# A change to a kernel

A Trainium2 kernel in Tile for eight cores. Each change is traced through the code before it is run; then its result is given, and at the end why.

## The inputs

From the reference program:

~~~python
kernel_name = 'mk_decoder_postln_d1_seqx_r8_d47cce'
~~~

The reference program's inputs, by name, type and shape, before any split over the cores:

~~~text
x: bfloat16 [16, 128, 256]
ctx_512: bfloat16 [16, 128, 64]
L0_xattn_Wq: bfloat16 [256, 256]
L0_xattn_Wkv_expand: bfloat16 [512, 64]
L0_xattn_Wout: bfloat16 [256, 256]
L0_ffn_gate_w: bfloat16 [256, 32]
L0_ffn_w_gate: bfloat16 [32, 256, 96]
L0_ffn_w_up: bfloat16 [32, 256, 96]
L0_ffn_w_down: bfloat16 [32, 96, 256]
~~~

## The kernel

This version passes the check below. Lines that stand in the diff are not repeated here, as marked.

~~~python
import ml_dtypes
import numpy as np
import concourse.bass as bass
from concourse import mybir
BF = mybir.dt.bfloat16
F32 = mybir.dt.float32
ALU = mybir.AluOpType
ACTF = mybir.ActivationFunctionType
AX = mybir.AxisListType
PSUM = bass.MemoryType.PSUM
EPS = 1e-5
def input_shard_spec():
    return {
        "x": (("core_a", "core_b", "hbm"), None, None),
        "ctx_512": (("core_a", "core_b", "hbm"), None, None),
    }
# ... lines 17 to 276 stand in the diff
                        pq[:, oc, :],
                        wqT[:, ic, oc * 128 : oc * 128 + 128],
                        x1T[:, ic, :],
# ... lines 280 to 303 stand in the diff
                        s3[:, h, :], kb[b][:, oc, h0 + h, :], qT[:, oc, :], start=False, stop=False
# ... lines 305 to 460 stand in the diff
~~~

## The check

Each version is built for the chip and then run in the instruction-level simulator with its race detector on. The run must end, and the outputs must be finite and agree with the reference within bounds. A version can fail by a data race, a semaphore race, a deadlock, NaN or inf, wrong values, a read of memory that it has not written, or a refusal by the build. The simulator fills memory that was never written with NaN and refuses most reads of bytes that still belong to an earlier tile. Tile gives a tile its slot at its first write; tiles of one tag take their slots in the order in which the code first writes them, while other ready work may be reordered; a deadlock over slots is found when the kernel is built.

## Change 1, to the kernel above

~~~diff
--- before.py
+++ after.py
@@ -17,260 +17,272 @@
 def _token_of_partition():
     p = np.arange(128)
     return (p // 64) * 64 + 2 * (p % 32) + (p // 32) % 2
+def _pack(parts):
+    off, cols, n = {}, [], 0
+    for k, v in parts.items():
+        off[k] = (n, v.shape[1])
+        n += v.shape[1]
+        cols.append(v)
+    return np.concatenate(cols, 1).astype(ml_dtypes.bfloat16), off
 def _constants():
     tok = _token_of_partition()
     p = np.arange(128)
-    parts = {}
-    parts["ident"] = np.eye(128)
-    parts["causal"] = np.where(p[None, :] > tok[:, None], -1e30, 0.0)
-    tri = np.zeros((128, 129))
-    tri[:, :128] = tok[:, None] < tok[None, :]
-    tri[:, 128] = 1.0
-    parts["tri"] = tri
-    sel = np.zeros((128, 16, 128))
-    for h in range(16):
-        sel[h, h] = 1.0
-    parts["sel"] = sel.reshape(128, -1)
-    eb = np.zeros((128, 8, 4, 32))
-    for e in range(32):
-        eb[e, e // 4, e % 4] = 1.0
-    parts["eb"] = eb.reshape(128, -1)
     hm = (p[:, None] // 16 == np.arange(8)[None, :]).astype(float)
     xbm = np.zeros((128, 2, 4, 32))
     for par in range(2):
         for m in range(4):
             xbm[:, par, m, :] = hm[:, 2 * m + par][:, None]
-    parts["xbm"] = xbm.reshape(128, -1)
     vbm = np.zeros((128, 2, 2, 4, 2, 16))
     for par in range(2):
         for m in range(4):
             vbm[32 * m : 32 * m + 32, par, :, m, par, :] = 1.0
-    parts["vbm"] = vbm.reshape(128, -1)
-    parts["vone"] = (p[:, None] // 32 == np.arange(4)[None, :]).astype(float)
-    off, cols = {}, []
-    n = 0
-    for k, v in parts.items():
-        off[k] = (n, v.shape[1])
-        n += v.shape[1]
-        cols.append(v)
-    return np.concatenate(cols, 1).astype(ml_dtypes.bfloat16), off, hm.astype(np.float32)
+    tri = np.zeros((128, 129))
+    tri[:, :128] = tok[:, None] < tok[None, :]
+    tri[:, 128] = 1.0
+    first = {"ident": np.eye(128), "xbm": xbm.reshape(128, -1)}
+    second = {
+        "vbm": vbm.reshape(128, -1),
+        "vone": (p[:, None] // 32 == np.arange(4)[None, :]).astype(float),
+        "causal": np.where(p[None, :] > tok[:, None], -1e30, 0.0),
+        "tri": tri,
+    }
+    sel = np.zeros((32, 16, 128))
+    for h in range(16):
+        sel[h, h] = 1.0
+    eb = np.zeros((32, 8, 4, 32))
+    for e in range(32):
+        eb[e, e // 4, e % 4] = 1.0
+    third = {"sel": sel.reshape(32, -1), "eb": eb.reshape(32, -1)}
+    return [_pack(q) for q in (first, second, third)], hm.astype(np.float32)
 def kernel(tc, ins, outs):
     nc = tc.nc
     out = outs[0]
     x, ctx = ins["x"], ins["ctx_512"]
     wq, wkv, wo = ins["L0_xattn_Wq"], ins["L0_xattn_Wkv_expand"], ins["L0_xattn_Wout"]
     gw, wgate, wup, wdown = (ins["L0_ffn_" + k] for k in ("gate_w", "w_gate", "w_up", "w_down"))
-    cnp, coff, hm_np = _constants()
-    cdram = nc.inline_tensor(cnp, name="cpack")
+    ENG = mybir.EngineType
+    packs, hm_np = _constants()
+    cdram = [nc.inline_tensor(p, name=f"cpack{i}") for i, (p, _) in enumerate(packs)]
     hdram = nc.inline_tensor(hm_np, name="hpack")
     pref = np.zeros((8, 2, 16), np.float32)
     for r in range(8):
         for b in range(2):
             pref[r, b, : 2 * r + b] = 1.0
     pdram = nc.inline_tensor(pref.reshape(8, 32), name="ppack")
-    pid = nc.sync.partition_id()
     with (
         tc.sbuf_pool(name="const", bufs=1) as cp,
-        tc.sbuf_pool(name="work", bufs=2) as wp,
-        tc.psum_pool(name="ps", bufs=8) as pp,
+        tc.psum_pool(name="ps", bufs=1) as pp,
     ):
-        def ps(shape, dtype=F32, name="ps"):
-            return pp.tile(shape, dtype, tag="bank", name=name)
-        xb = [cp.tile([128, 256], BF, name=f"xb{b}") for b in range(2)]
-        xv = [cp.tile([128, 4, 256], BF, name=f"xv{b}") for b in range(2)]
-        for b in range(2):
+        uid = [0]
+        def bank(k, shape, dtype=F32):
+            uid[0] += 1
+            return pp.tile(shape, dtype, name=f"ps{uid[0]}", offset=2048 * k)
+        def sb(shape, dtype, name):
+            return cp.tile(shape, dtype, name=name)
+        xb = [sb([128, 256], BF, f"xb{b}") for b in range(2)]
+        cpk = [sb(list(p.shape), BF, f"cpk{i}") for i, (p, _) in enumerate(packs)]
+        def load_x(b):
             for s in range(2):
                 v = x[b, s * 64 : s * 64 + 64, :].rearrange("(i par) c -> par i c", par=2)
-                for par in range(2):
-                    g = 2 * s + par
-                    nc.sync.dma_start(out=xb[b][g * 32 : g * 32 + 32, :], in_=v[par])
-        cpk = cp.tile([128, cnp.shape[1]], BF, name="cpk")
-        nc.scalar.dma_start(out=cpk[:], in_=cdram[:, :])
-        hm = cp.tile([128, 8], F32, name="hm")
-        nc.scalar.dma_start(out=hm[:], in_=hdram[:, :])
-        ctxs = cp.tile([128, 2, 64], BF, name="ctxs")
+                nc.sync.dma_start(out=xb[b][s * 64 : s * 64 + 64, :], in_=v)
+        load_x(0)
+        nc.scalar.dma_start(out=cpk[0][:], in_=cdram[0][:, :])
+        load_x(1)
+        ctxs = sb([128, 2, 64], BF, "ctxs")
         nc.scalar.dma_start(out=ctxs[:], in_=ctx[:, :, :].rearrange("b s c -> s b c"))
-        wkvn = cp.tile([128, 4, 2, 64], BF, name="wkvn")
-        for d in range(2):
-            nc.scalar.dma_start(out=wkvn[:, :, d, :], in_=wkv[:, :].rearrange("(a p) c -> p a c", p=128))
-        for b in range(2):
+        xv = [sb([128, 4, 256], BF, f"xv{b}") for b in range(2)]
+        def load_xv(b):
             v = x[b].rearrange("(s j par) c -> j s (par c)", s=2, par=2)
             for m in range(4):
                 nc.sync.dma_start(
                     out=xv[b][m * 32 : m * 32 + 32, :, :].rearrange("j (s p) c -> j s (p c)", s=2), in_=v
                 )
-        wqn = cp.tile([128, 2, 256], BF, name="wqn")
-        nc.scalar.dma_start(out=wqn[:], in_=wq[:, :].rearrange("(a p) c -> p a c", p=128))
-        won = cp.tile([128, 2, 256], BF, name="won")
-        nc.scalar.dma_start(out=won[:], in_=wo[:, :].rearrange("(a p) c -> p a c", p=128))
-        gws = cp.tile([128, 2, 32], BF, name="gws")
-        nc.scalar.dma_start(out=gws[:], in_=gw[:, :].rearrange("(p c) e -> p c e", c=2))
-        prf = cp.tile([32, 2, 16], F32, name="prf")
-        nc.sync.dma_start(
+        wkvn = sb([128, 4, 64], BF, "wkvn")
+        nc.scalar.dma_start(out=wkvn[:], in_=wkv[:, :].rearrange("(a p) c -> p a c", p=128))
+        load_xv(0)
+        nc.sync.dma_start(out=cpk[1][:], in_=cdram[1][:, :])
+        wqn = sb([128, 2, 256], BF, "wqn")
+        nc.sync.dma_start(out=wqn[:], in_=wq[:, :].rearrange("(a p) c -> p a c", p=128))
+        load_xv(1)
+        nc.sync.dma_start(out=cpk[2][:], in_=cdram[2][:, :])
+        hm = sb([128, 8], F32, "hm")
+        nc.gpsimd.dma_start(out=hm[:], in_=hdram[:, :])
+        won = sb([128, 2, 256], BF, "won")
+        nc.sync.dma_start(out=won[:], in_=wo[:, :].rearrange("(a p) c -> p a c", p=128))
+        gws = sb([128, 2, 32], BF, "gws")
+        nc.sync.dma_start(out=gws[:], in_=gw[:, :].rearrange("(p c) e -> p c e", c=2))
+        pid = nc.gpsimd.partition_id()
+        prf = sb([32, 2, 16], F32, "prf")
+        nc.gpsimd.dma_start(
             out=prf[:].rearrange("e b t -> e (b t)"),
             in_=pdram[bass.ds(pid, 1), :].to_broadcast([32, 32]),
         )
-        wgs = cp.tile([128, 2, 3072], BF, name="wgs")
-        wus = cp.tile([128, 2, 3072], BF, name="wus")
-        wds = cp.tile([128, 8, 3, 256], BF, name="wds")
-        for q in range(4):
-            e0 = q * 8
+        wgs = sb([128, 2, 3072], BF, "wgs")
+        wus = sb([128, 2, 3072], BF, "wus")
+        wds = sb([128, 8, 3, 256], BF, "wds")
+        for q in range(2):
+            e0 = q * 16
             for ws, wd in ((wgs, wgate), (wus, wup)):
                 for c in range(2):
                     nc.sync.dma_start(
-                        out=ws[:, c, e0 * 96 : e0 * 96 + 768].rearrange("p (e i) -> p e i", i=96),
-                        in_=wd[e0 : e0 + 8].rearrange("e (p c) i -> c p e i", c=2)[c],
+                        out=ws[:, c, e0 * 96 : e0 * 96 + 1536].rearrange("p (e i) -> p e i", i=96),
+                        in_=wd[e0 : e0 + 16].rearrange("e (p c) i -> c p e i", c=2)[c],
                     )
         nc.sync.dma_start(
             out=wds[:].rearrange("p t k h -> p t (k h)"),
             in_=wdown[:, :, :].rearrange("e i h -> (e i h)").rearrange("(t p f) -> p t f", t=8, p=128),
         )
-        def C(name, p=128):
-            o, w = coff[name]
-            return cpk[:p, o : o + w]
-        ident = C("ident")
-        causal = C("causal")
+        def C(i, name, p=128):
+            o, w = packs[i][1][name]
+            return cpk[i][:p, o : o + w]
+        ident = C(0, "ident")
+        causal = C(1, "causal")
         identb = ident.unsqueeze(1).to_broadcast([128, 4, 128])
         causalb = causal.unsqueeze(1).to_broadcast([128, 4, 128])
-        mhalf = cp.tile([128, 1], F32, name="mhalf")
+        xbm = C(0, "xbm").rearrange("p (r m i) -> p r m i", r=2, m=4)
+        vbm = C(1, "vbm").rearrange("p (r c f) -> p r c f", r=2, c=2)
+        sel = C(2, "sel", 16).rearrange("p (h k) -> p h k", h=16)
+        eb = C(2, "eb", 32).rearrange("e (t f) -> e t f", t=8)
+        mhalf = sb([128, 1], F32, "mhalf")
         nc.gpsimd.memset(mhalf[:], -0.5)
-        p0 = ps([128, 128], BF)
-        nc.tensor.transpose(p0[:], ctxs[:].rearrange("s b c -> s (b c)"), ident)
-        ctxT = cp.tile([128, 128], BF, name="ctxT")
-        nc.vector.tensor_copy(ctxT[:], p0[:])
-        p1 = ps([128, 4, 128], BF)
-        for a in range(4):
-            nc.tensor.transpose(p1[:, a, :], wkvn[:, a].rearrange("p d c -> p (d c)"), ident)
-        wkvT = cp.tile([128, 512], BF, name="wkvT")
-        nc.vector.tensor_copy(wkvT[:], p1[:].rearrange("p a f -> p (a f)"))
-        def transposed_weight(wn, name):
-            wt = cp.tile([128, 2, 256], BF, name=name)
-            for ic in range(2):
-                pt = ps([128, 256], BF)
-                for oc in range(2):
-                    nc.tensor.transpose(
-                        pt[:, oc * 128 : oc * 128 + 128], wn[:, oc, ic * 128 : ic * 128 + 128], ident
-                    )
-                nc.scalar.copy(wt[:, ic, :], pt[:])
-            return wt
-        kb, vaug = [], []
-        for b in range(2):
-            r = slice(b * 64, b * 64 + 64)
-            kt = wp.tile([128, 2, 128], BF, name="kt")
-            pk = ps([128, 2, 128])
-            for oc in range(2):
-                nc.tensor.matmul(
-                    pk[:, oc, :], wkvT[r, oc * 128 : oc * 128 + 128], ctxT[r, :], start=True, stop=True
-                )
-            nc.scalar.copy(kt[:], pk[:])
-            kbt = cp.tile([128, 2, 8, 128], BF, name=f"kb{b}")
-            for h in range(8):
-                nc.gpsimd.tensor_scalar(kbt[:, :, h, :], kt[:], hm[:, h : h + 1], None, ALU.mult)
-            kb.append(kbt)
-            pv = ps([128, 256])
-            nc.tensor.matmul(pv[:], ctxT[r, :], wkvT[r, 256:512], start=True, stop=True)
-            va = cp.tile([128, 16, 17], BF, name=f"va{b}")
-            nc.gpsimd.memset(va[:, :, 16:17], 1.0)
-            nc.scalar.copy(va[:, :, 0:16], pv[:].rearrange("p (h c) -> p h c", h=16))
-            vaug.append(va)
-        wqT = transposed_weight(wqn, "wqT")
-        woT = transposed_weight(won, "woT")
-        vbm = C("vbm").rearrange("p (r f) -> p r f", r=2)
-        vb = []
-        for b in range(2):
-            t = cp.tile([128, 4, 2, 132], BF, name=f"vb{b}")
-            for g in range(4):
-                for c in range(2):
-                    nc.gpsimd.tensor_tensor(
-                        t[:, g, c, 0:128],
-                        xv[b][:, g, c * 128 : c * 128 + 128],
-                        vbm[:, g % 2, c * 128 : c * 128 + 128],
-                        ALU.mult,
-                    )
-                    nc.gpsimd.tensor_copy(t[:, g, c, 128:132], C("vone"))
-            vb.append(t)
         def layernorm(z, o, tag):
-            st = wp.tile([128, 6], F32, name="st" + tag)
+            st = sb([128, 6], F32, "st" + tag)
             nc.vector.bn_stats(st[:], z)
-            ag = wp.tile([128, 2], F32, name="ag" + tag)
+            ag = sb([128, 2], F32, "ag" + tag)
             nc.vector.bn_aggr(ag[:], st[:])
-            ve = wp.tile([128, 1], F32, name="ve" + tag)
-            nc.gpsimd.tensor_scalar(ve[:], ag[:, 1:2], EPS, None, ALU.add)
-            rs = wp.tile([128, 1], F32, name="rs" + tag)
+            ve = sb([128, 1], F32, "ve" + tag)
+            nc.vector.tensor_scalar(ve[:], ag[:, 1:2], EPS, None, ALU.add)
+            rs = sb([128, 1], F32, "rs" + tag)
             nc.gpsimd.tensor_tensor(rs[:], ve[:], mhalf[:], ALU.pow)
             nc.vector.tensor_scalar(o, z, ag[:, 0:1], rs[:], ALU.subtract, ALU.mult)
-        x2T = cp.tile([128, 2, 256], BF, name="x2T")
-        x2n, wt_sb, msel, pos = [], [], [], []
-        cnt = cp.tile([32, 2], F32, name="cnt")
-        for b in range(2):
-            pxt = ps([128, 2, 128], BF)
+        x1n = [None, None]
+        def self_attention(b):
+            k0 = 3 * b
+            pxt = bank(k0, [128, 2, 128], BF)
             for c in range(2):
                 nc.tensor.transpose(pxt[:, c, :], xb[b][:, c * 128 : c * 128 + 128], ident)
-            xT = wp.tile([128, 2, 128], BF, name="xT")
+            xT = sb([128, 2, 128], BF, f"xT{b}")
             nc.scalar.copy(xT[:], pxt[:])
-            xB = wp.tile([128, 2, 4, 4, 32], BF, name="xB")
-            xbm = C("xbm").rearrange("p (r m i) -> p r m i", r=2, m=4)
-            for c in range(2):
-                for g in range(4):
-                    nc.vector.tensor_tensor(
-                        xB[:, c, g],
-                        xT[:, c, g * 32 : g * 32 + 32].unsqueeze(1).to_broadcast([128, 4, 32]),
-                        xbm[:, g % 2],
-                        ALU.mult,
-                    )
-            s1 = ps([128, 8, 32])
+            xB = sb([128, 2, 2, 2, 4, 32], BF, f"xB{b}")
+            xTv = xT[:].rearrange("p c (s r i) -> p (c s) r i", s=2, r=2)
+            xBv = xB[:].rearrange("p c s r m i -> p (c s) r m i")
+            for par in range(2):
+                nc.vector.tensor_tensor(
+                    xBv[:, :, par],
+                    xTv[:, :, par, :].unsqueeze(2).to_broadcast([128, 4, 4, 32]),
+                    xbm[:, par].unsqueeze(1).to_broadcast([128, 4, 4, 32]),
+                    ALU.mult,
+                )
+            s1 = bank(k0 + 1, [128, 8, 32])
             for c in range(2):
                 for g in range(4):
                     nc.tensor.matmul(
                         s1[g * 32 : g * 32 + 32, c * 4 : c * 4 + 4, :].rearrange("p m j -> p (m j)"),
                         xT[:, c, g * 32 : g * 32 + 32],
-                        xB[:, c, g].rearrange("p m i -> p (m i)"),
+                        xB[:, c, g // 2, g % 2].rearrange("p m i -> p (m i)"),
                         start=True,
                         stop=True,
                     )
-            m1 = wp.tile([128, 8], F32, name="m1")
+            m1 = sb([128, 8], F32, f"m1{b}")
             nc.vector.tensor_reduce(m1[:], s1[:], AX.X, ALU.max)
-            s1s = wp.tile([128, 8, 32], F32, name="s1s")
+            s1s = sb([128, 8, 32], F32, f"s1s{b}")
             nc.vector.tensor_tensor(
                 s1s[:], s1[:], m1[:].unsqueeze(2).to_broadcast([128, 8, 32]), ALU.subtract
             )
-            p1t = wp.tile([128, 256], BF, name="p1t")
+            p1t = sb([128, 256], BF, f"p1t{b}")
             nc.scalar.activation(p1t[:], s1s[:].rearrange("p m j -> p (m j)"), ACTF.Exp, scale=0.25)
-            ppt = ps([128, 2, 128], BF)
+            vb = sb([128, 4, 2, 132], BF, f"vb{b}")
+            for par in range(2):
+                nc.vector.tensor_tensor(
+                    vb[:, par::2, :, 0:128],
+                    xv[b][:, par::2, :].rearrange("p s (c f) -> p s c f", c=2),
+                    vbm[:, par].unsqueeze(1).to_broadcast([128, 2, 2, 128]),
+                    ALU.mult,
+                )
+            nc.vector.tensor_copy(
+                vb[:, :, :, 128:132].rearrange("p g c f -> p (g c) f"),
+                C(1, "vone").unsqueeze(1).to_broadcast([128, 8, 4]),
+            )
+            ppt = bank(k0 + 2, [128, 2, 128], BF)
             for c in range(2):
                 nc.tensor.transpose(ppt[:, c, :], p1t[:, c * 128 : c * 128 + 128], ident)
-            pT = wp.tile([128, 2, 128], BF, name="pT")
+            pT = sb([128, 2, 128], BF, f"pT{b}")
             nc.scalar.copy(pT[:], ppt[:])
-            o1 = ps([128, 2, 132])
+            o1 = bank(k0, [128, 2, 132])
             for c in range(2):
                 for g in range(4):
                     nc.tensor.matmul(
                         o1[g * 32 : g * 32 + 32, c, :],
                         pT[:, c, g * 32 : g * 32 + 32],
-                        vb[b][:, g, c, :],
+                        vb[:, g, c, :],
                         start=True,
                         stop=True,
                     )
-            r1 = wp.tile([128, 2, 4], F32, name="r1")
+            r1 = sb([128, 2, 4], F32, f"r1{b}")
             nc.vector.reciprocal(r1[:], o1[:, :, 128:132])
-            a1 = wp.tile([128, 2, 4, 32], F32, name="a1")
-            for c in range(2):
-                nc.vector.tensor_tensor(
-                    a1[:, c],
-                    o1[:, c, 0:128].rearrange("p (m f) -> p m f", m=4),
-                    r1[:, c].unsqueeze(2).to_broadcast([128, 4, 32]),
-                    ALU.mult,
-                )
-            z1 = wp.tile([128, 256], F32, name="z1")
+            a1 = sb([128, 2, 4, 32], F32, f"a1{b}")
+            nc.vector.tensor_tensor(
+                a1[:],
+                o1[:, :, 0:128].rearrange("p c (m f) -> p c m f", m=4),
+                r1[:].unsqueeze(3).to_broadcast([128, 2, 4, 32]),
+                ALU.mult,
+            )
+            z1 = sb([128, 256], F32, f"z1{b}")
             nc.vector.tensor_tensor(z1[:], a1[:].rearrange("p c m f -> p (c m f)"), xb[b][:], ALU.add)
-            x1n = wp.tile([128, 256], BF, name="x1n")
-            layernorm(z1[:], x1n[:], "1")
-            px1 = ps([128, 2, 128], BF)
-            for c in range(2):
-                nc.tensor.transpose(px1[:, c, :], x1n[:, c * 128 : c * 128 + 128], ident)
-            x1T = wp.tile([128, 2, 128], BF, name="x1T")
+            x1n[b] = sb([128, 256], BF, f"x1n{b}")
+            layernorm(z1[:], x1n[b][:], f"1{b}")
+        kb = [sb([128, 2, 8, 128], BF, f"kb{b}") for b in range(2)]
+        vaug = [sb([128, 16, 17], BF, f"va{b}") for b in range(2)]
+        for b in range(2):
+            nc.gpsimd.memset(vaug[b][:, :, 16:17], 1.0)
+        wqT = sb([128, 2, 256], BF, "wqT")
+        woT = sb([128, 2, 256], BF, "woT")
+        kvT = {}
+        def transposed_weight(wn, wt, k):
+            pt = bank(k, [128, 2, 256], BF)
+            for ic in range(2):
+                for oc in range(2):
+                    nc.tensor.transpose(
+                        pt[:, ic, oc * 128 : oc * 128 + 128], wn[:, oc, ic * 128 : ic * 128 + 128], ident
+                    )
+            nc.scalar.copy(wt[:], pt[:])
+        def prep_kv_weights():
+            p0 = bank(6, [64, 2, 128], BF)
+            for b in range(2):
+                nc.tensor.transpose(p0[:, b, :], ctxs[:, b, :], ident)
+            ctxT = sb([64, 2, 128], BF, "ctxT")
+            nc.scalar.copy(ctxT[:], p0[:])
+            p1 = bank(7, [64, 4, 128], BF)
+            for a in range(4):
+                nc.tensor.transpose(p1[:, a, :], wkvn[:, a], ident)
+            wkvT = sb([64, 512], BF, "wkvT")
+            nc.scalar.copy(wkvT[:], p1[:].rearrange("p a f -> p (a f)"))
+            kvT["c"], kvT["w"] = ctxT, wkvT
+        def prep_kv(b):
+            ctxT, wkvT = kvT["c"], kvT["w"]
+            pk = bank(6, [128, 2, 128])
+            for oc in range(2):
+                nc.tensor.matmul(
+                    pk[:, oc, :], wkvT[:, oc * 128 : oc * 128 + 128], ctxT[:, b, :], start=True, stop=True
+                )
+            kt = sb([128, 2, 128], BF, f"kt{b}")
+            nc.scalar.copy(kt[:], pk[:])
+            for h in range(8):
+                nc.vector.tensor_scalar(kb[b][:, :, h, :], kt[:], hm[:, h : h + 1], None, ALU.mult)
+            pv = bank(7, [128, 256])
+            nc.tensor.matmul(pv[:], ctxT[:, b, :], wkvT[:, 256:512], start=True, stop=True)
+            nc.scalar.copy(vaug[b][:, :, 0:16], pv[:].rearrange("p (h c) -> p h c", h=16))
+        x2n = [None, None]
+        x2T = [sb([128, 2, 128], BF, f"x2T{b}") for b in range(2)]
+        last_exp = []
+        def cross_attention(b):
+            k0 = 3 * b
+            px1 = bank(k0 + 1, [128, 2, 128], BF)
+            for c in range(2):
+                nc.tensor.transpose(px1[:, c, :], x1n[b][:, c * 128 : c * 128 + 128], ident)
+            x1T = sb([128, 2, 128], BF, f"x1T{b}")
             nc.scalar.copy(x1T[:], px1[:])
-            pq = ps([128, 2, 128])
+            pq = bank(k0 + 2, [128, 2, 128])
             for oc in range(2):
                 for ic in range(2):
                     nc.tensor.matmul(
@@ -280,24 +292,23 @@
                         start=ic == 0,
                         stop=ic == 1,
                     )
-            qT = wp.tile([128, 2, 128], BF, name="qT")
+            qT = sb([128, 2, 128], BF, f"qT{b}")
             nc.scalar.copy(qT[:], pq[:])
-            negm = wp.tile([128, 16], BF, name="negm")
+            negm = sb([128, 16], BF, f"negm{b}")
             for hg in range(4):
                 oc, h0 = hg // 2, (hg % 2) * 4
-                s2 = ps([128, 4, 128])
+                s2 = bank(k0 + hg % 3, [128, 4, 128])
                 nc.tensor.matmul(s2[:], ident, causalb, start=True, stop=False)
                 nc.tensor.matmul(s2[:], qT[:, oc, :], kb[b][:, oc, h0 : h0 + 4, :], start=False, stop=True)
                 nc.vector.tensor_reduce(negm[:, hg * 4 : hg * 4 + 4], s2[:], AX.X, ALU.max, negate=True)
-            pm = ps([16, 128], BF)
+            pm = bank(k0 + 1, [16, 128], BF)
             nc.tensor.transpose(pm[:], negm[:], ident)
-            nmT = wp.tile([16, 128], BF, name="nmT")
+            nmT = sb([16, 128], BF, f"nmT{b}")
             nc.vector.tensor_copy(nmT[:], pm[:])
-            sel = C("sel", 16).rearrange("p (h k) -> p h k", h=16)
-            o2 = ps([128, 16, 17], name="o2")
+            o2 = bank(k0 + 1, [128, 16, 17])
             for hg in range(4):
                 oc, h0 = hg // 2, (hg % 2) * 4
-                s3 = ps([128, 4, 128])
+                s3 = bank(k0 + 2 * ((hg + 1) % 2), [128, 4, 128])
                 nc.tensor.matmul(s3[:], causal, identb, start=True, stop=False)
                 for h in range(4):
                     nc.tensor.matmul(
@@ -305,156 +316,197 @@
                     )
                 for h in range(4):
                     nc.tensor.matmul(s3[:, h, :], sel[:, hg * 4 + h, :], nmT[:], start=False, stop=h == 3)
-                et = wp.tile([128, 4, 128], BF, name="et", bufs=4)
-                nc.scalar.activation(et[:], s3[:], ACTF.Exp, scale=0.25)
+                et = sb([128, 4, 128], BF, f"et{b}{hg}")
+                i = nc.scalar.activation(et[:], s3[:], ACTF.Exp, scale=0.25)
+                last_exp.append(i)
                 for h in range(4):
                     nc.tensor.matmul(
                         o2[:, hg * 4 + h, :], et[:, h, :], vaug[b][:, hg * 4 + h, :], start=True, stop=True
                     )
-            r2 = wp.tile([128, 16], F32, name="r2")
+            r2 = sb([128, 16], F32, f"r2{b}")
             nc.vector.reciprocal(r2[:], o2[:, :, 16])
-            a2 = wp.tile([128, 16, 16], BF, name="a2")
+            a2 = sb([128, 16, 16], BF, f"a2{b}")
             nc.vector.tensor_tensor(
                 a2[:], o2[:, :, 0:16], r2[:].unsqueeze(2).to_broadcast([128, 16, 16]), ALU.mult
             )
-            pa = ps([128, 2, 128], BF)
+            pa = bank(k0 + 2, [128, 2, 128], BF)
             a2f = a2[:].rearrange("p h c -> p (h c)")
             for c in range(2):
                 nc.tensor.transpose(pa[:, c, :], a2f[:, c * 128 : c * 128 + 128], ident)
-            aT = wp.tile([128, 2, 128], BF, name="aT")
+            aT = sb([128, 2, 128], BF, f"aT{b}")
             nc.scalar.copy(aT[:], pa[:])
-            po = ps([128, 256])
+            po = bank(k0, [128, 256])
             for c in range(2):
                 nc.tensor.matmul(po[:], aT[:, c, :], woT[:, c, :], start=c == 0, stop=c == 1)
-            z2 = wp.tile([128, 256], F32, name="z2")
-            nc.vector.tensor_tensor(z2[:], po[:], x1n[:], ALU.add)
-            x2 = cp.tile([128, 256], BF, name=f"x2_{b}")
-            layernorm(z2[:], x2[:].rearrange("t (p c) -> t p c", c=2).rearrange("t p c -> t (p c)"), "2")
-            x2n.append(x2)
-            px2 = ps([128, 2, 128], BF)
+            z2 = sb([128, 256], F32, f"z2{b}")
+            nc.vector.tensor_tensor(z2[:], po[:], x1n[b][:], ALU.add)
+            x2 = sb([128, 256], BF, f"x2_{b}")
+            layernorm(z2[:], x2[:], f"2{b}")
+            x2n[b] = x2
+            px2 = bank(k0 + 1, [128, 2, 128], BF)
             for c in range(2):
                 nc.tensor.transpose(px2[:, c, :], x2[:].rearrange("t (p c) -> t c p", c=2)[:, c, :], ident)
-            nc.scalar.copy(x2T[:, :, b * 128 : b * 128 + 128], px2[:])
-            pl = ps([128, 32])
-            for c in range(2):
-                nc.tensor.matmul(
-                    pl[:], x2T[:, c, b * 128 : b * 128 + 128], gws[:, c, :], start=c == 0, stop=c == 1
-                )
-            lg = wp.tile([128, 32], F32, name="lg")
+            nc.scalar.copy(x2T[b][:], px2[:])
+        cnt = sb([32, 2], F32, "cnt")
+        wt_sb, pos = [None, None], [None, None]
+        def router(b):
+            k0 = 3 * b
+            pl = bank(k0 + 2, [128, 32])
+            for c in range(2):
+                nc.tensor.matmul(pl[:], x2T[b][:, c, :], gws[:, c, :], start=c == 0, stop=c == 1)
+            lg = sb([128, 32], F32, f"lg{b}")
             nc.vector.tensor_copy(lg[:], pl[:])
-            mx = wp.tile([128, 8], F32, name="mx")
+            mx = sb([128, 8], F32, f"mx{b}")
             nc.vector.max(mx[:], lg[:])
-            rep = wp.tile([128, 32], F32, name="rep")
+            rep = sb([128, 32], F32, f"rep{b}")
             nc.vector.match_replace(rep[:], mx[:], lg[:], -3e38)
-            ms = wp.tile([128, 32], BF, name="ms")
+            ms = sb([128, 32], BF, f"ms{b}")
             nc.vector.tensor_tensor(ms[:], rep[:], lg[:], ALU.not_equal)
-            lm = wp.tile([128, 32], F32, name="lm")
+            pps = bank(k0 + 2, [32, 129])
+            nc.tensor.matmul(pps[:], ms[:], C(1, "tri"), start=True, stop=True)
+            nc.vector.tensor_copy(cnt[:, b : b + 1], pps[:, 128:129])
+            pos[b] = sb([32, 128], F32, f"pos{b}")
+            nc.vector.tensor_copy(pos[b][:], pps[:, 0:128])
+            lm = sb([128, 32], F32, f"lm{b}")
             nc.vector.tensor_scalar(lm[:], lg[:], mx[:, 0:1], None, ALU.subtract)
-            ee = wp.tile([128, 32], F32, name="ee")
-            nc.scalar.activation(ee[:], lm[:], ACTF.Exp)
-            em = wp.tile([128, 32], F32, name="em")
-            es = wp.tile([128, 1], F32, name="es")
+            th = sb([128, 32], F32, f"th{b}")
+            nc.scalar.activation(th[:], lm[:], ACTF.Tanh, scale=0.5)
+            dn = sb([128, 32], F32, f"dn{b}")
+            nc.vector.tensor_scalar(dn[:], th[:], -1.0, 1.0, ALU.mult, ALU.add)
+            rd = sb([128, 32], F32, f"rd{b}")
+            nc.vector.reciprocal(rd[:], dn[:])
+            ee = sb([128, 32], F32, f"ee{b}")
+            nc.vector.scalar_tensor_tensor(ee[:], th[:], 1.0, rd[:], ALU.add, ALU.mult)
+            em = sb([128, 32], F32, f"em{b}")
+            es = sb([128, 1], F32, f"es{b}")
             nc.vector.scalar_tensor_tensor(em[:], ee[:], 1.0, ms[:], ALU.mult, ALU.mult, accum_out=es[:])
-            er = wp.tile([128, 1], F32, name="er")
+            er = sb([128, 1], F32, f"er{b}")
             nc.vector.reciprocal(er[:], es[:])
-            wr = wp.tile([128, 32], BF, name="wr")
+            wr = sb([128, 32], BF, f"wr{b}")
             nc.vector.tensor_scalar(wr[:], em[:], er[:], None, ALU.mult)
-            pw = ps([32, 128], BF)
+            pw = bank(k0 + 2, [32, 128], BF)
             nc.tensor.transpose(pw[:], wr[:], ident)
-            wtt = cp.tile([32, 128], BF, name=f"wtt{b}")
-            nc.scalar.copy(wtt[:], pw[:])
-            wt_sb.append(wtt)
-            pps = ps([32, 129])
-            nc.tensor.matmul(pps[:], ms[:], C("tri"), start=True, stop=True)
-            pos_sb = cp.tile([32, 128], F32, name=f"pos{b}")
-            nc.vector.tensor_copy(pos_sb[:], pps[:, 0:128])
-            nc.vector.tensor_copy(cnt[:, b : b + 1], pps[:, 128:129])
-            pos.append(pos_sb)
-        call = cp.tile([32, 8, 2], F32, name="call")
-        with tc.collective(replica_groups=[list(range(8))], shared_outs=[call[:]], sems=1) as cc:
-            (recv,) = cc.sems
-            inc = cc.remote_dma_broadcast_einops(call[:], cnt[:], remote_sem=recv, repeat="R p f -> S p R f")
-            cc.wait_inc(recv, inc, acquire=[call[:]])
-        cm = cp.tile([32, 2, 16], F32, name="cm")
-        nc.vector.tensor_tensor(
-            cm[:],
-            call[:].rearrange("e r b -> e (r b)").unsqueeze(1).to_broadcast([32, 2, 16]),
-            prf[:],
-            ALU.mult,
-        )
-        base = cp.tile([32, 2], F32, name="base")
-        nc.vector.tensor_reduce(base[:], cm[:], AX.X, ALU.add)
-        thr = cp.tile([32, 2], F32, name="thr")
-        nc.vector.tensor_scalar(thr[:], base[:], -1.0, 1024.0, ALU.mult, ALU.add)
-        wtf = cp.tile([32, 2, 128], BF, name="wtf")
-        for b in range(2):
-            nc.vector.scalar_tensor_tensor(
-                wtf[:, b, :], pos[b][:], thr[:, b : b + 1], wt_sb[b][:], ALU.is_lt, ALU.mult
-            )
-        wbs = cp.tile([128, 8, 256], BF, name="wbs")
-        eb = C("eb", 32).rearrange("e (t f) -> e t f", t=8)
-        h2 = cp.tile([128, 8, 3, 256], BF, name="h2")
-        h3 = cp.tile([128, 8, 3, 256], BF, name="h3")
+            wt_sb[b] = sb([32, 128], BF, f"wtt{b}")
+            nc.scalar.copy(wt_sb[b][:], pw[:])
         def wslice(w, t, k, c):
             return w[:, c, t * 384 + k : t * 384 + k + 382 : 3]
-        for j in range(12):
-            pg = ps([128, 2, 256], name="pg")
-            pu = ps([128, 2, 256], name="pu")
-            for w, pt in ((wgs, pg), (wus, pu)):
-                for a in range(2):
-                    t, k = divmod(2 * j + a, 3)
-                    for c in range(2):
-                        nc.tensor.matmul(
-                            pt[:, a, :], wslice(w, t, k, c), x2T[:, c, :], start=c == 0, stop=c == 1
-                        )
-            sg = wp.tile([128, 512], BF, name="sg", bufs=3)
-            nc.scalar.activation(sg[:], pg[:].rearrange("p a f -> p (a f)"), ACTF.Silu)
+        h2 = [sb([128, 8, 3, 128], BF, f"h2_{b}") for b in range(2)]
+        h3 = [sb([128, 8, 3, 128], BF, f"h3_{b}") for b in range(2)]
+        silu_n = [0]
+        def experts_up(b):
+            h2f = h2[b][:].rearrange("p t k f -> p (t k f)")
+            for j in range(6):
+                kg, ku = ((6, 7), (0, 1))[silu_n[0] % 2]
+                silu_n[0] += 1
+                pg = bank(kg, [128, 4, 128])
+                pu = bank(ku, [128, 4, 128])
+                for w, pt in ((wgs, pg), (wus, pu)):
+                    for a in range(4):
+                        t, k = divmod(4 * j + a, 3)
+                        for c in range(2):
+                            nc.tensor.matmul(
+                                pt[:, a, :], wslice(w, t, k, c), x2T[b][:, c, :], start=c == 0, stop=c == 1
+                            )
+                sg = sb([128, 512], BF, f"sg{b}{j}")
+                i = nc.scalar.activation(sg[:], pg[:].rearrange("p a f -> p (a f)"), ACTF.Silu)
+                tc.add_manual_dep(
+                    i.ins,
+                    last_exp[-1].ins.name,
+                    mybir.DependencyInfo(mybir.DependencyClass.NoSync, mybir.DependencyReason.DATA),
+                    reason="one table switch",
+                )
+                nc.vector.tensor_tensor(
+                    h2f[:, j * 512 : j * 512 + 512], sg[:], pu[:].rearrange("p a f -> p (a f)"), ALU.mult
+                )
+        wbs = sb([128, 8, 256], BF, "wbs")
+        def exchange_counts():
+            call = sb([32, 8, 2], F32, "call")
+            with tc.collective(replica_groups=[list(range(8))], shared_outs=[call[:]], sems=1) as cc:
+                (recv,) = cc.sems
+                inc = cc.remote_dma_broadcast_einops(
+                    call[:], cnt[:], remote_sem=recv, repeat="R p f -> S p R f"
+                )
+                cc.wait_inc(recv, inc, acquire=[call[:]])
+            cm = sb([32, 2, 16], F32, "cm")
             nc.vector.tensor_tensor(
-                h2[:].rearrange("p t k f -> p (t k f)")[:, j * 512 : j * 512 + 512],
-                sg[:],
-                pu[:].rearrange("p a f -> p (a f)"),
+                cm[:],
+                call[:].rearrange("e r b -> e (r b)").unsqueeze(1).to_broadcast([32, 2, 16]),
+                prf[:],
                 ALU.mult,
             )
-        for tt in range(4):
-            pwb = ps([128, 2, 256], name="pwb")
-            for a in range(2):
-                nc.tensor.matmul(
-                    pwb[:, a, :],
-                    eb[:, 2 * tt + a, :],
-                    wtf[:].rearrange("e b s -> e (b s)"),
-                    start=True,
-                    stop=True,
-                )
-            nc.scalar.copy(wbs[:, 2 * tt : 2 * tt + 2, :], pwb[:])
-        py = [ps([128, 256], name=f"py{b}") for b in range(2)]
-        for t in range(8):
-            nc.vector.tensor_tensor(
-                h3[:, t], h2[:, t], wbs[:, t, :].unsqueeze(1).to_broadcast([128, 3, 256]), ALU.mult
-            )
-            for k in range(3):
-                for b in range(2):
+            base = sb([32, 2], F32, "base")
+            nc.vector.tensor_reduce(base[:], cm[:], AX.X, ALU.add)
+            thr = sb([32, 2], F32, "thr")
+            nc.vector.tensor_scalar(thr[:], base[:], -1.0, 1024.0, ALU.mult, ALU.add)
+            wtf = sb([32, 2, 128], BF, "wtf")
+            for b in range(2):
+                nc.vector.scalar_tensor_tensor(
+                    wtf[:, b, :], pos[b][:], thr[:, b : b + 1], wt_sb[b][:], ALU.is_lt, ALU.mult
+                )
+            for tt in range(4):
+                pwb = bank(3 + tt % 2, [128, 2, 256])
+                for a in range(2):
                     nc.tensor.matmul(
-                        py[b][:],
-                        h3[:, t, k, b * 128 : b * 128 + 128],
-                        wds[:, t, k, :],
-                        start=t == 0 and k == 0,
-                        stop=t == 7 and k == 2,
-                    )
-        mine = cp.tile([128, 512], BF, name="mine")
-        for b in range(2):
-            z3 = wp.tile([128, 256], F32, name="z3")
-            nc.vector.tensor_tensor(z3[:], py[b][:], x2n[b][:], ALU.add)
-            layernorm(z3[:], mine[:, b * 256 : b * 256 + 256], "3")
-        every = cp.tile([128, 8, 512], BF, name="every")
-        with tc.collective(replica_groups=[list(range(8))], shared_outs=[every[:]], sems=1) as cc:
-            (recv,) = cc.sems
-            inc = cc.remote_dma_broadcast_einops(every[:], mine[:], remote_sem=recv, repeat="R p f -> S p R f")
-            cc.wait_inc(recv, inc, acquire=[every[:]])
-        ov = out[:, :, :].rearrange("n (s i par) c -> s par i n c", s=2, par=2)
-        for s in range(2):
-            for par in range(2):
-                g = 2 * s + par
-                (nc.sync if par else nc.scalar).dma_start(
-                    out=ov[s, par],
-                    in_=every[g * 32 : g * 32 + 32].rearrange("p r (b c) -> p (r b) c", b=2),
-                )
+                        pwb[:, a, :],
+                        eb[:, 2 * tt + a, :],
+                        wtf[:].rearrange("e b s -> e (b s)"),
+                        start=True,
+                        stop=True,
+                    )
+                nc.scalar.copy(wbs[:, 2 * tt : 2 * tt + 2, :], pwb[:])
+        ov = out[:, :, :].rearrange("(r b) (s i par) c -> b s par i r c", b=2, s=2, par=2)
+        def experts_down(b):
+            py = bank(5 if b else 2, [128, 256])
+            for tt in range(4):
+                nc.vector.tensor_tensor(
+                    h3[b][:, 2 * tt : 2 * tt + 2],
+                    h2[b][:, 2 * tt : 2 * tt + 2],
+                    wbs[:, 2 * tt : 2 * tt + 2, b * 128 : b * 128 + 128]
+                    .unsqueeze(2)
+                    .to_broadcast([128, 2, 3, 128]),
+                    ALU.mult,
+                )
+                for t in (2 * tt, 2 * tt + 1):
+                    for k in range(3):
+                        nc.tensor.matmul(
+                            py[:],
+                            h3[b][:, t, k, :],
+                            wds[:, t, k, :],
+                            start=t == 0 and k == 0,
+                            stop=t == 7 and k == 2,
+                        )
+            return py
+        def finish(b, py):
+            mine = sb([128, 256], BF, f"mine{b}")
+            z3 = sb([128, 256], F32, f"z3{b}")
+            nc.vector.tensor_tensor(z3[:], py[:], x2n[b][:], ALU.add)
+            layernorm(z3[:], mine[:], f"3{b}")
+            every = sb([128, 8, 256], BF, f"every{b}")
+            with tc.collective(replica_groups=[list(range(8))], shared_outs=[every[:]], sems=1) as cc:
+                (recv,) = cc.sems
+                inc = cc.remote_dma_broadcast_einops(
+                    every[:], mine[:], remote_sem=recv, repeat="R p f -> S p R f"
+                )
+                cc.wait_inc(recv, inc, acquire=[every[:]])
+            for s in range(2):
+                for par in range(2):
+                    g = 2 * s + par
+                    nc.sync.dma_start(out=ov[b, s, par], in_=every[g * 32 : g * 32 + 32])
+        self_attention(0)
+        prep_kv_weights()
+        prep_kv(0)
+        transposed_weight(wqn, wqT, 6)
+        self_attention(1)
+        cross_attention(0)
+        prep_kv(1)
+        transposed_weight(won, woT, 7)
+        router(0)
+        cross_attention(1)
+        router(1)
+        experts_up(0)
+        exchange_counts()
+        experts_up(1)
+        py0 = experts_down(0)
+        py1 = experts_down(1)
+        finish(0, py0)
+        finish(1, py1)
~~~

### Trace

1. Hunks, in order.
 - Constants: one pack becomes three (`cpk0` 384 columns, `cpk1` 773, `cpk2` 3072 on 32 partitions).
 - Pools: `work` goes; every SBUF tile gets its own name in `const`; PSUM tiles get a fixed bank by `offset=2048 * k`.
 - Loads: `load_x` one DMA per half, `load_xv` split, `wkvn` no longer doubled, `hm` and `prf` on gpsimd, expert weights in two halves.
 - `self_attention(b)`: banks 3b to 3b+2, fused products for `xB`, `vb`, `a1`.
 - `prep_kv_weights`, `prep_kv`, `transposed_weight`: banks 6 and 7; fill `kb`, `vaug`, `wqT`, `woT`.
 - `cross_attention(b)`, `router(b)`: banks 3b to 3b+2; the exp becomes a Tanh form.
 - `experts_up(b)`: bank pairs (6,7) and (0,1), a manual edge. `exchange_counts`: banks 3, 4. `experts_down`: 2, 5. `finish(b)`: one collective each.
 - The call list at the end sets the order of all of it.

2. Do the packed constants keep their indices? `vbm` is 2·2·4·2·16 = 512 columns, plus 4, 128 and 129, giving 773. `sel` is read as `C(2, "sel", 16)`, inside its 32 rows, and `eb` on 32 rows has `eb[e, e // 4, e % 4]` as before. The values match the removed ones.

3. `load_x`: the destination is [64, 256], the source [2, 32, 256]. For s=0, partition 32·par+i receives token 2i+par, the same mapping as the removed per-`par` copies. Element counts agree at 16384. The Trainium skill describes DMAs whose two sides have differently split dims, so the hardware does not forbid it; whether the builder does is not printed.

4. Fused products. `xTv[:, :, par, :]` has 4 blocks of stride 64, broadcast to [128, 4, 4, 32]; block c=1, s=1, par=1 is columns 96 to 127 of c=1, which is g=3, and the matmul reads `xB[:, c, g // 2, g % 2]`, the same place. `vb[:, par::2]` takes g = par and par+2, as g % 2 did. `a1`, `vb` and `h3` each have three free dims, so each pattern fits a three-dimensional tensor operand. These close.

5. Banks. In `self_attention(0)`: `pxt` 0, `s1` 1, `ppt` 2, `o1` 0 after `xT` has read `pxt`. In `cross_attention(0)`: `px1` 1, `pq` 2, `s2` on 0, 1, 2, 0, `pm` and then `o2` on 1, `s3` on 2, 0, 2, 0, `pa` 2, `po` 0, `px2` 1 after `a2` has read `o2`. No tile is needed after a later one on its bank has been written. `experts_up` j=0 uses 6, 7, j=1 uses 0, 1, and the twelfth pair is 0, 1 again. `pwb` uses 3, 4 after `po` and `px2` of b=1; `py` 2 and 5 follow `pw`. `pg` is 4·128·4 = 2048 bytes, exactly one bank. Its four groups follow one another, so a later start clears only bits, which the Trainium skill says leave the data of finished groups in place.

6. The key path. `ctxs[:, b, :]` is [128, 64] and transposes to [64, 128]; `wkvT` is [64, 512]. Both operands now start at partition 0 with K=64. `pk` and `pv` are shaped as before.

7. Softmax by Tanh: (1+t)/(1−t) with t = tanh(l/2) equals exp(l). For l ≤ 0 the denominator lies between 1 and 2, so no division by zero occurs.

8. Who writes each of the moved weights before its first read? The calls run in this order:
 `self_attention(0)`, `prep_kv_weights()`, `prep_kv(0)`, `transposed_weight(wqn, wqT, 6)`, `self_attention(1)`, `cross_attention(0)`, `prep_kv(1)`, `transposed_weight(won, woT, 7)`.
 `wqT` is written before `cross_attention(0)` reads it in `pq`. `kb[0]` and `vaug[0]` are written by `prep_kv(0)`, and `kb[1]`, `vaug[1]` before `cross_attention(1)`.
 `woT` differs. Inside `cross_attention(0)` stands
 `nc.tensor.matmul(po[:], aT[:, c, :], woT[:, c, :], start=c == 0, stop=c == 1)`.
 The only writer of `woT` is `nc.scalar.copy(wt[:], pt[:])` in `transposed_weight(won, woT, 7)`, called two calls later. `woT = sb([128, 2, 256], BF, "woT")` only declares the tile.

9. Can a dependency turn that order round? Dependencies are drawn from the order in which the code issues accesses. At the time of the `po` matmul for b=0, `woT` has no earlier write, so no read-after-write edge exists. The later copy becomes a write-after-read and is made to wait for the matmul. Reordering therefore cannot place the copy first. In the removed code `woT = transposed_weight(won, "woT")` stood before the batch loop, so this is new. A tile also receives its slot at its first write, so at this read `woT` has neither bytes nor an owner.

10. Remaining places. `experts_up(0)` runs after `cross_attention(1)`, so `last_exp[-1]` is the last Exp of b=1; the edge orders ScalarE work only. `cnt` has both columns written by the two routers before `exchange_counts`. `ov[b, s, par]` is [32, 8, 256] and matches `every`. `wds` and `x2T[b]` are written before use. Nothing else fails in these lines.

11. Weighing: the differing shapes in `load_x` and the fixed offsets are only possible concerns. The read of `woT` before any write is certain on every schedule, since program order fixes it. If it ran on, NaN would flow through `z2` into b=0 of the output, but the read itself comes first. The builder might instead object to a tile with no slot. The forecast is a failure by a read of memory that was never written.

Verdict before the run: it reads memory that it has not written, or goes out of bounds (chance of passing: 4 in 100).

### Result

The version read memory that it had not written, or went out of bounds.

~~~text
concourse.bass_interp.WorkerFailure: Worker process crashed during simulation: 1 (exit code 1), 2 (exit code 1), 3 (exit code 1), 4 (exit code 1), 5 (exit code 1), 6 (exit code 1), 7 (exit code 1), 8 (exit code 1)
Worker 1 raised RuntimeError: Attempt to read data for sbuf tensor woT_159 (id: 29) accessed memory that's uninitialized
(The other workers' errors are in this exception's `raised`, and on stderr.)
~~~

## Trying a fix

Steps 8 and 9 found this: `woT_159`, uninitialized on workers 1 to 8, is `woT`, which `po` reads in `cross_attention(0)`. The repair must issue its only writer, `transposed_weight(won, woT, 7)`, before that call; moving this one call keeps the rest of the new schedule.

~~~diff
--- before.py
+++ after.py
@@ -498,7 +498,7 @@
         transposed_weight(wqn, wqT, 6)
         self_attention(1)
+        transposed_weight(won, woT, 7)
         cross_attention(0)
         prep_kv(1)
-        transposed_weight(won, woT, 7)
         router(0)
         cross_attention(1)
~~~

The copy into `woT` now precedes both `po` reads in program order. `won` is loaded near the start, and bank 7 passes from `pv` of b=0 to `pt` and then to `pv` of b=1, each finished before the next. No tile or byte is added. The code after `po` has not been seen to pass, so a fault in the router, the experts or the collectives could still show. That leaves a moderate risk. Chance of passing: 85 in 100.

The patched version passed the check.

The patched version passed, which confirms the order of `woT`'s write and reads and lets the code after `po` complete in the check; it was not run on a chip. The patch cures the fault and keeps the rest of the change. Besides the real dependency it turns round one order on bank 7: `pv` of b=1 now comes after the copy out of `pt`, where before `pt` came after the copy out of that `pv`. The writer had to be issued before the `po` matmul, not necessarily before the whole call of `cross_attention(0)`. One clause of the try is too wide: only "Worker 1 raised RuntimeError" names `woT_159`; for workers 2 to 8 the message gives just "exit code 1".

## Why change 1 failed

Dependencies follow the order in which the code issues accesses, so a read issued before its tile's only write has nothing to wait for, and the later write must wait behind the read. This rests on the message together with the code's order.

Before the change, `woT = transposed_weight(won, "woT")` stood ahead of the batch loop and protected both reads. A chip would be harmed too: the `po` product for b=0 would use whatever bytes lie there (not run).

The trace in hindsight. The forecast was right, and steps 8 and 9 decided it. One clause went too far: step 9 says that at this read `woT` has neither bytes nor an owner, but the build went through and the simulator placed the read in `woT_159`, so the tile had bytes, only unwritten ones. Step 3 left the builder's acceptance of the differently split shapes in `load_x` open; reaching simulation and the pass of the patched version settle it for the build and simulator. Step 11 thought the builder might object to the unwritten tile; it did not, and the simulator stopped at the read. The pass of the patched version also leaves the fixed banks of step 5 without a complaint from the check.

To carry over. When a change turns inline preparation into helper functions called from a list at the end, check for each tile declared up front that its write is issued before its first read, following the calls in order and looking inside each helper's body.
